# A change to a kernel

A Trainium2 kernel in raw Bass. Each change is traced through the code before it is run; then its result is given, and at the end why.

## The inputs

From the reference program:

~~~python
kernel_name = 'mk_xattn_ffn_d1_seqx_r2_94c7ef'
~~~

The reference program's inputs, by name, type and shape:

~~~text
x: float32 [16, 224, 512]
ctx_1024: float32 [16, 750, 512]
mask_BxS2_ik0: int32 [16, 750]
L0_xattn_Wq: float32 [512, 512]
L0_xattn_bq: float32 [512]
L0_xattn_Wk: float32 [512, 512]
L0_xattn_bk: float32 [512]
L0_xattn_Wv: float32 [512, 512]
L0_xattn_bv: float32 [512]
L0_xattn_Wo: float32 [512, 512]
L0_xattn_bo: float32 [512]
L0_ffn_w_gate: float32 [2048, 512]
L0_ffn_w_up: float32 [2048, 512]
L0_ffn_w_down: float32 [512, 2048]
~~~

## The kernel

This version passes the check below. Parts that the changes do not touch are left out, as marked.

~~~python
from contextlib import ExitStack
import concourse.bass as bass
from concourse import mybir
ALU = mybir.AluOpType
ACT = mybir.ActivationFunctionType
AX = mybir.AxisListType
F32 = mybir.dt.float32
F32R = mybir.dt.float32r
BF16 = mybir.dt.bfloat16
FP16 = mybir.dt.float16
I32 = mybir.dt.int32
P = 128
B, SQ, SK, H = 16, 224, 750, 512
NH, HD = 16, 32
INNER = 2048
KC = H // P
TOK = B * SQ
TILES = TOK // P
QT = SQ // 2
WIN = 192
CH = WIN // 2
STARTS = [SK - WIN, SK - 2 * WIN, SK - 3 * WIN, 0]
OVERLAP = 4 * WIN - SK
NWIN = len(STARTS)
UH = NH // 2
UNITS = B * NH // UH
RING = 4
VC = HD + 1
VP = 3 * VC
# ... lines 30 to 35 stand in the diff
EPS = 1e-5
NBLK = INNER // 512
IC = INNER // P
def at_least(eng, sem, value):
    if not isinstance(value, int) or value > 0:
        eng.wait_ge(sem, value)
def consts_phase(nc, c, d):
    with ExitStack() as ctx:
        sb = lambda n, s, t: ctx.enter_context(nc.sbuf_tensor(n, s, t))
        sem = lambda n: ctx.enter_context(nc.semaphore(n))
# ... lines 46 to 48 left out
        mask_w = sb("mask_w", [B, NWIN, WIN], F32)
        mbias = sb("mbias", [B, NWIN, WIN], F32R)
# ... lines 51 to 56 left out
        pm = ctx.enter_context(nc.psum_tensor("pm", [CH, NWIN * 2 * B], F32))
# ... lines 58 to 75 left out
        def _(pool):
# ... lines 77 to 80 left out
            nc.gpsimd.memset(c["half"][:], -0.5).then_inc(ident_ready, 1)
            nc.gpsimd.memset(c["ones"][:], 1.0).then_inc(ident_ready, 1)
        @block.vector
        def _(dve):
            dve.wait_ge(loaded, 96)
            dve.wait_ge(ident_ready, 3)
            nc.vector.tensor_copy(c["ident_bf"][:], c["ident"][:]).then_inc(finished, 1)
# ... lines 88 to 93 left out
            nc.vector.memset(mask_w[:, NWIN - 1, WIN - OVERLAP:WIN], 0.0).then_inc(chain, 1)
# ... lines 95 to 107 left out
        def _(pe):
# ... lines 109 to 111 left out
            for w in range(NWIN):
                for h in range(2):
                    at = (w * 2 + h) * B
                    nc.tensor.transpose(pm[:, at:at + B], mask_w[:, w, h * CH:(h + 1) * CH], c["ident"][0:B, 0:B])
            nc.tensor.transpose(pe_flag[:], early[:], c["ident"][0:B, 0:B])
# ... lines 117 to 122 left out
def split_weights_phase(nc, c, d, tag, names):
    with ExitStack() as ctx:
        raw = {n: ctx.enter_context(nc.sbuf_tensor(f"{tag}raw_{n}", [P, KC, H], F32)) for n in names}
        loaded = {n: ctx.enter_context(nc.semaphore(f"{tag}raw_loaded_{n}")) for n in names}
        hi_ready = ctx.enter_context(nc.semaphore(tag + "w_hi"))
        lo_ready = ctx.enter_context(nc.semaphore(tag + "w_lo"))
        block = ctx.enter_context(nc.Block())
        @block.sync
        def _(sp):
            for n in names:
                sp.dma_start(raw[n][:], d[n].rearrange("(c p) n -> p c n", p=P)).then_inc(loaded[n], 16)
        @block.scalar
        def _(act):
            for n in names:
                act.wait_ge(loaded[n], 16)
                nc.scalar.activation(c[n][:, 0], raw[n][:], ACT.Copy).then_inc(hi_ready, 1)
        @block.vector
        def _(dve):
            for k, n in enumerate(names):
                dve.wait_ge(hi_ready, k + 1)
                nc.vector.tensor_tensor(c[n][:, 1], raw[n][:], c[n][:, 0].bitcast(F32), ALU.subtract).then_inc(lo_ready, 1)
def ternary_phase(nc, c, d):
    mats = ["gate", "up", "down"]
    with ExitStack() as ctx:
# ... lines 147 to 153 stand in the diff
        inv = sb("inv", [P, 3], F32)
        tot = ctx.enter_context(nc.psum_tensor("tot", [P, 8], F32))
        pt = [ctx.enter_context(nc.psum_tensor(f"pt{i}", [P, 8, P], BF16)) for i in range(2)]
        loaded = [sem(f"f_loaded{m}") for m in range(3)]
        summed, totalled, chain = sem("f_summed"), sem("f_totalled"), sem("f_chain")
        scaled, rounded, turned, placed = sem("f_scaled"), sem("f_rounded"), sem("f_turned"), sem("f_placed")
        block = ctx.enter_context(nc.Block())
        GROUPS = 8
# ... lines 162 to 171 stand in the diff
            def place(m):
                for g in range(GROUPS):
                    act.wait_ge(turned, m * GROUPS + g + 1)
# ... lines 175 to 179 left out
                        a, h = g // 2, g % 2
                        dst = c["down"][:].rearrange("p i (o q) -> p o i q", q=P)[:, a, 8 * h:8 * h + 8]
                    nc.scalar.activation(dst, src, ACT.Copy).then_inc(placed, 1)
# ... lines 183 to 190 stand in the diff
            for m, name in enumerate(mats):
                dve.wait_ge(totalled, m + 1)
                nc.vector.tensor_scalar(c["wmean"][:, m:m + 1], tot[:, m:m + 1], 1.0 / (INNER * H), 1e-5,
                                        ALU.mult, ALU.max).then_inc(chain, 1)
# ... lines 195 to 201 stand in the diff
                dve.wait_ge(scaled, 2 * m + 2)
                if m:
                    dve.wait_ge(turned, m * GROUPS)
                nc.vector.tensor_scalar(tern[:], r[:], -MAGIC, None, ALU.add).then_inc(rounded, 1)
        @block.tensor
        def _(pe):
            for m, name in enumerate(mats):
                pe.wait_ge(summed, m + 1)
                nc.tensor.matmul(tot[:, m:m + 1], c["ones"][:], part[:, m:m + 1], start=True, stop=True).then_inc(totalled, 1)
                pe.wait_ge(rounded, m + 1)
                for g in range(GROUPS):
                    n = m * GROUPS + g
                    at_least(pe, placed, n - 1)
                    for k in range(8):
                        at = (g * 8 + k) * P
                        ins = nc.tensor.transpose(pt[g % 2][:, k, :], tern[:, at:at + P], c["ident_bf"][:])
                    ins.then_inc(turned, 1)
def kv_phase(nc, c, d, tag, windows, sems, done=0):
    S4 = 4 * CH
    steps = len(windows) * B // 2
    with ExitStack() as ctx:
        sb = lambda n, s, t: ctx.enter_context(nc.sbuf_tensor(tag + n, s, t))
        ps = lambda n, s, t: ctx.enter_context(nc.psum_tensor(tag + n, s, t))
        def sem(name):
            if name not in sems:
                sems[name] = nc.alloc_semaphore(name="kv_" + name)
            return sems[name]
        x = [sb(f"x{i}", [CH, H], F32) for i in range(4)]
        xT = [sb(f"xT{i}", [P, 2, KC, S4], F32R) for i in range(2)]
        kout = [sb(f"kout{i}", [P, 2, S4], F32R) for i in range(KC)]
        v32 = [sb(f"v32_{i}", [CH, H], F32) for i in range(2)]
        v1f = [sb(f"v1f_{i}", [CH, H], F32) for i in range(2)]
        vout = [sb(f"vout{i}", [CH, NH, 3, VC], BF16) for i in range(4)]
        pT = [ps(f"pT{i}", [P, KC, CH], F32) for i in range(2)]
        pK = [ps(f"pK{i}", [P, S4], F32) for i in range(4)]
        pV = [ps(f"pV{i}", [CH, H], F32) for i in range(2)]
        x_loaded = [sem(f"x_loaded{i}") for i in range(4)]
        turned, hi_ready, lo_ready = sem("turned"), sem("hi_ready"), sem("lo_ready")
# ... lines 240 to 246 left out
        def schedule(eng, step):
            per, nw = 2 * len(windows), len(windows)
            turns = steps // per
            def unit(i, k):
# ... lines 251 to 258 stand in the diff
            turn(turns - 1, last=True)
        @block.sync
        def _(sp):
            def load(n, par, pair, w):
                for j in range(4):
# ... lines 264 to 285 stand in the diff
            for j in range(4):
                sp.wait_ge(v_stored[j], 16 * (done + steps))
        @block.tensor
        def _(pe):
            def turn_rows(n, par, pair, w, j):
                pe.wait_ge(x_loaded[j], 16 * n + 16)
                at_least(pe, lo_ready, 4 * n + j - 1)
                for k in range(KC):
                    ins = nc.tensor.transpose(pT[j % 2][:, k, :], x[j][:, k * P:(k + 1) * P], c["ident"][0:CH, 0:CH])
                ins.then_inc(turned, 1)
            def keys(n, par, pair, w, m):
# ... lines 297 to 304 left out
            def values(n, par, pair, w, j):
                at_least(pe, v_taken, 4 * n + j - 1)
                for t, (a, b) in enumerate(((0, 0), (0, 1), (1, 0))):
                    for k in range(KC):
# ... lines 309 to 315 stand in the diff
                    if ahead:
                        turn_rows(*ahead, m)
                for j in range(4):
                    if now:
                        values(*now, j)
            schedule(pe, step)
        @block.scalar
        def _(act):
            def high_rows(n, par, pair, w, j):
# ... lines 325 to 327 left out
                nc.scalar.activation(xT[par][:, 0, :, j * CH:(j + 1) * CH], pT[j % 2][:], ACT.Copy).then_inc(hi_ready, 1)
            def high_keys(n, par, pair, w, m):
# ... lines 330 to 332 left out
            def masked_values(n, par, pair, w, j):
                act.wait_ge(v_ready, 4 * n + j + 1)
                at_least(act, v_rest, 4 * n + j - 1)
                nc.scalar.activation(v32[j % 2][:], pV[j % 2][:], ACT.Copy,
                                     scale=c["mask_col"][:, w, j % 2, bass.ds(2 * pair + j // 2, 1)]).then_inc(v_taken, 1)
            def middle_part(n, par, pair, w, j):
# ... lines 339 to 345 stand in the diff
                    if ahead:
                        high_rows(*ahead, m)
                if now:
                    for j in range(4):
                        masked_values(*now, j)
                        if j:
                            middle_part(*now, j - 1)
                    middle_part(*now, 3)
            schedule(act, step)
        @block.vector
        def _(dve):
            def low_rows(n, par, pair, w, j):
                if j == 0:
                    at_least(dve, v_ready, 4 * n - 4)
                dve.wait_ge(hi_ready, 4 * n + j + 1)
                nc.vector.tensor_tensor(xT[par][:, 1, :, j * CH:(j + 1) * CH], pT[j % 2][:],
                                        xT[par][:, 0, :, j * CH:(j + 1) * CH].bitcast(F32), ALU.subtract).then_inc(lo_ready, 1)
            def low_keys(n, par, pair, w, m):
                dve.wait_ge(k_hi, KC * n + m + 1)
                nc.vector.scalar_tensor_tensor(out=kout[m][:, 1, :], in0=pK[m][:], scalar=c["bk"][:, m:m + 1],
                                               in1=kout[m][:, 0, :].bitcast(F32), op0=ALU.add, op1=ALU.subtract).then_inc(k_lo, 1)
            def high_part(n, par, pair, w, j):
                dve.wait_ge(v_taken, 4 * n + j + 1)
# ... lines 369 to 375 stand in the diff
                    if ahead:
                        low_rows(*ahead, m)
                if now:
                    for j in range(4):
                        high_part(*now, j)
            schedule(dve, step)
        @block.gpsimd
        def _(pool):
# ... lines 384 to 386 left out
            pool.wait_ge(v_zeroed, 2 if done else 1)
            def rest(n, par, pair, w, j):
# ... lines 389 to 393 left out
                nc.gpsimd.tensor_copy(vout[j][:, :, 0, 0:1], c["mask_col"][:, w, j % 2, bass.ds(2 * pair + j // 2, 1)]
                                      .rearrange("k (a b) -> k a b", a=1).to_broadcast([CH, NH, 1])).then_inc(v_marked, 1)
            def low_part(n, par, pair, w, j):
                pool.wait_ge(v_mid, 4 * n + j + 1)
# ... lines 398 to 404 stand in the diff
                        if j:
                            low_part(*now, j - 1)
                    low_part(*now, 3)
            schedule(pool, step)
def q_phase(nc, c, d):
    NT = 512
    with ExitStack() as ctx:
        sb = lambda n, s, t: ctx.enter_context(nc.sbuf_tensor("q_" + n, s, t))
        ps = lambda n, s, t: ctx.enter_context(nc.psum_tensor("q_" + n, s, t))
        sem = lambda n: ctx.enter_context(nc.semaphore("q_" + n))
# ... lines 415 to 426 left out
        turned, hi_ready, lo_ready = sem("turned"), sem("hi_ready"), sem("lo_ready")
# ... lines 428 to 431 left out
        def schedule(eng, part):
            part(-2, 0, "n")
            part(-1, 1, "nt")
            part(0, 0, "ntm")
            with eng.Fori(0, (STEPS - 3) // 2) as i:
                part(2 * i + 1, 1, "ntm")
                part(2 * i + 2, 0, "ntm")
            part(STEPS - 2, 1, "tm")
            part(STEPS - 1, 0, "m")
        @block.sync
        def _(sp):
            def part(n, par, stages):
# ... lines 444 to 457 left out
        def _(pool):
            def part(n, par, stages):
                if "n" in stages:
                    pool.wait_ge(veps_ready, n + 3)
                    nc.gpsimd.tensor_tensor(rstd[:], veps[:], c["half"][:, 0:4], ALU.pow).then_inc(rstd_ready, 1)
            schedule(pool, part)
        @block.vector
        def _(dve):
# ... lines 466 to 483 left out
            def part(n, par, stages):
                for m in range(KC):
# ... lines 486 to 490 left out
                    if "t" in stages:
                        if m == 0:
                            at_least(dve, q_ready, KC * n)
                        dve.wait_ge(hi_ready, 4 * (n + 1) + m + 1)
# ... lines 495 to 501 left out
        def _(act):
            def part(n, par, stages):
                for m in range(KC):
# ... lines 505 to 508 left out
                    if "t" in stages:
# ... lines 510 to 512 left out
                        nc.scalar.activation(xT[1 - par][:, 0, :, m * P:(m + 1) * P], pT[m % 2][:], ACT.Copy).then_inc(hi_ready, 1)
            schedule(act, part)
        @block.tensor
        def _(pe):
            def part(n, par, stages):
                for m in range(KC):
# ... lines 519 to 527 left out
                    if "t" in stages:
                        pe.wait_ge(normed, 4 * (n + 1) + m + 1)
                        at_least(pe, lo_ready, 4 * (n + 1) + m - 1)
                        for k in range(KC):
                            ins = nc.tensor.transpose(pT[m % 2][:, k, :], xn[m][:, k * P:(k + 1) * P], c["ident"][:])
                        ins.then_inc(turned, 1)
            schedule(pe, part)
FAST, MAXIMA, WEIGHTS = range(3)
def attention_phase(nc, c, d, tag, mode, sems, acc=None):
    fast, maxima, weights = mode == FAST, mode in (FAST, MAXIMA), mode in (FAST, WEIGHTS)
    ring = RING if fast else 2
    PAIRS = UH // 2
    LOADS = 7
    held = PAIRS if fast else 2
    with ExitStack() as ctx:
        sb = lambda n, s, t: ctx.enter_context(nc.sbuf_tensor(tag + n, s, t))
        ps = lambda n, s, t: ctx.enter_context(nc.psum_tensor(tag + n, s, t))
        def sem(name):
            if maxima and not weights:
                return ctx.enter_context(nc.semaphore(tag + name))
# ... lines 548 to 555 stand in the diff
            vh = [sb(f"vh{i}", [CH, 2, UH, VP], BF16) for i in range(ring)]
            nm = [sb(f"nm{i}", [UH, 2, SQ], F32R) for i in range(ring)]
            p32 = [sb(f"p32_{i}", [CH, 2, 2 * SQ], F32) for i in range(held)]
            phi = [sb(f"phi{i}", [CH, 2, 2 * SQ], FP16) for i in range(held)]
            plo = [sb(f"plo{i}", [CH, 2, 2 * SQ], FP16) for i in range(held)]
            ou = [sb(f"ou{i}", [QT, 2 * UH, VC], F32) for i in range(2)]
            rs = [sb(f"rs{i}", [QT, 2 * UH], F32) for i in range(2)]
# ... lines 563 to 568 stand in the diff
            rows_turned, row_high, rows_split = sem("rows_turned"), sem("row_high"), sem("rows_split")
            v_loaded = [sem(f"v_loaded{i}") for i in range(ring)]
            rows_loaded = [sem(f"rows_loaded{i}") for i in range(ring)]
            e_ready, p_ready, hi_ready, lo_ready = sem("e_ready"), sem("p_ready"), sem("hi_ready"), sem("lo_ready")
            o_ready, o_taken, inverted, normed = sem("o_ready"), sem("o_taken"), sem("inverted"), sem("normed")
# ... lines 574 to 576 left out
        def unit(turn, slot):
            return (turn, slot, 2 * turn + slot // 2, 0)
        def back(turn, slot, k):
            if slot >= k:
                return unit(turn, slot - k)
            first = isinstance(turn, int) and turn == 0
            return None if first else unit(turn - 1, slot - k + ring)
        def schedule(eng, step):
            if fast:
# ... lines 586 to 591 left out
                for s in range(3):
                    step(*([None] * (s + 1)), *(unit(turns - 1, 3 - k) for k in range(3 - s)))
                return
            for w in range(NWIN):
# ... lines 596 to 598 left out
                        step(u if maxima else None, None, u if weights else None, None)
                both(0)
                with eng.Fori(1, B) as batch:
# ... lines 602 to 610 stand in the diff
                    at_least(sp, s_ready, UH * (n - ring + 1))
                rows = slice((s % 2) * UH * HD, (s % 2 + 1) * UH * HD)
                for r, part in enumerate((0, 1, 0)):
                    sp.dma_start(qh[s][r * HD:(r + 1) * HD, :, :].bitcast(F32),
                                 d["qT"][part, rows, bass.ds(b * SQ, SQ)].rearrange("(h d) t -> d h t", d=HD)).then_inc(loaded[s], 16)
                for r, part in enumerate((0, 0, 1)):
                    sp.dma_start(kh[s][r * HD:(r + 1) * HD, :, :].bitcast(F32),
                                 d["kT"][w, part, rows, bass.ds(b * WIN, WIN)].rearrange("(h d) t -> d h t", d=HD)).then_inc(loaded[s], 16)
                sp.dma_start(kh[s][ROWS:ROWS + 1, :, :].bitcast(F32),
                             d["mbias"][bass.ds(b, 1), w:w + 1, :].to_broadcast([1, UH, WIN])).then_inc(loaded[s], 16)
                if weights:
                    at_least(sp, o_ready, PAIRS * (n - ring + 1))
                    sp.dma_start(vh[s][:], d["v"][w, bass.ds(b, 1), :, (s % 2) * UH * VP:(s % 2 + 1) * UH * VP]
                                 .rearrange("a (c k) (h x) -> k (a c) h x", k=CH, x=VP)).then_inc(v_loaded[s], 16)
            def rows_in(turn, s, b, w):
                sp.wait_ge(rows_split, 2 * (ring * turn + s) + 2)
                for part in range(2):
                    sp.dma_start(qh[s][ROWS + 1 + part:ROWS + 2 + part, :, :].bitcast(F32),
                                 nm[s][:, part, :].bitcast(F32)).then_inc(rows_loaded[s], 16)
            def store(turn, s, b, w):
                sp.wait_ge(normed, ring * turn + s + 1 if fast else 2 * b + s + 1)
                sp.dma_start(d["o"][bass.ds(b * SQ, SQ), (s % 2) * UH * HD:(s % 2 + 1) * UH * HD].rearrange("(a q) x -> q a x", a=2),
                             on[s][:].rearrange("q a h x -> q a (h x)")).then_inc(o_stored[s], 16)
            if fast:
                def step(now, before, older):
                    if now:
                        load(*now)
                    if before:
                        rows_in(*before)
                    if older:
                        store(*older)
                turns = UNITS // ring
                for s in range(ring):
                    step(unit(0, s), back(0, s, 2), None)
                with sp.Fori(1, turns) as turn:
                    for s in range(ring):
                        step(unit(turn, s), back(turn, s, 2), unit(turn - 1, s))
                for s in range(ring):
                    step(None, unit(turns - 1, s + 2) if s < 2 else None, unit(turns - 1, s))
                for s in range(ring):
                    sp.wait_ge(o_stored[s], 16 * UNITS // ring)
            else:
                def unit_in_turn(now, last, before, old):
                    u = now or before
                    load(*u)
                    if weights:
                        rows_in(*u)
                        if u[3] == NWIN - 1:
                            store(*u)
                schedule(sp, unit_in_turn)
                if weights:
                    for s in range(ring):
                        sp.wait_ge(o_stored[s], 16 * UNITS // ring)
        @block.gpsimd
# ... lines 665 to 672 stand in the diff
                n = ring * turn + s
                for p in range(PAIRS):
                    pool.wait_ge(hi_ready, PAIRS * n + p + 1)
                    at_least(pool, o_ready, PAIRS * n + p - held + 1)
                    nc.gpsimd.tensor_tensor(plo[p % held][:], p32[p % held][:], phi[p % held][:], ALU.subtract).then_inc(lo_ready, 1)
            schedule(pool, lambda now, last, before, old: low_parts(*before) if before else None)
        @block.scalar
        def _(act):
            if not weights:
                return
            def exponentials(turn, s, b, w):
                n = ring * turn + s
                for p in range(PAIRS):
# ... lines 686 to 696 stand in the diff
                at_least(pe, max_done, UH * n + h - 1)
# ... lines 698 to 705 stand in the diff
                if p == 0:
                    pe.wait_ge(loaded[s], 16 * LOADS * turn + 16 * LOADS)
                    pe.wait_ge(rows_loaded[s], 32 * turn + 32)
# ... lines 709 to 717 stand in the diff
                if p == 0:
                    pe.wait_ge(v_loaded[s], 16 * turn + 16)
                pe.wait_ge(lo_ready, PAIRS * n + p + 1)
                at_least(pe, o_taken, PAIRS * n + p - 1)
                for k in range(2):
                    for q in range(2):
                        for x in range(2):
                            for half in range(2):
                                at = half * SQ + q * QT
                                src = (phi, plo)[x][p % held]
                                cols = VP if x == 0 else 2 * VC
                                ins = nc.tensor.matmul(pO[p % 2][:, 2 * k + q, 0:cols], src[:, k, at:at + QT],
# ... lines 730 to 753 stand in the diff
                        values(*before, p - 2)
                if before and not fast:
                    values(*before, 2)
                    values(*before, 3)
# ... lines 758 to 763 stand in the diff
                nc.vector.tensor_reduce(mx[s][:, :, h], pS[h % 2][:, 0:2 * WIN].rearrange("q (a k) -> q a k", a=2),
                                        AX.X, ALU.max, negate=True).then_inc(max_done, 1)
            def keep(turn, s, b, w):
                n = ring * turn + s
                dve.wait_ge(max_done, UH * n + UH)
                kept = acc["mx"][:, bass.ds(2 * b + s, 1), :]
                now = mx[s][:].rearrange("q a h -> q (a h)").rearrange("q (o x) -> q o x", o=1)
                if w == 0:
                    nc.vector.tensor_copy(kept, now).then_inc(chain, 1)
# ... lines 773 to 781 stand in the diff
                nc.vector.tensor_copy(nm[s][:, 0, at], row).then_inc(row_high, 1)
# ... lines 783 to 793 stand in the diff
                nc.vector.tensor_reduce(ou[s % 2][:, 4 * p:4 * p + 4, :], pO[p % 2][:].rearrange("q g (t x) -> q g x t", t=3),
                                        AX.X, ALU.add).then_inc(o_taken, 1)
            def normalise(turn, s, b, w):
                n = ring * turn + s
                dve.wait_ge(o_taken, PAIRS * n + PAIRS)
# ... lines 799 to 802 left out
                for q in range(2):
                    grouped = ou[s % 2][:].rearrange("q (h a) x -> q a h x", a=2)[:, q, :, 1:VC]
                    factor = r[:].rearrange("q (h a) -> q a h", a=2)[:, q, :].rearrange("q (h o) -> q h o", o=1)
                    ins = nc.vector.tensor_tensor(on[s][:, q], grouped, factor.to_broadcast([QT, UH, HD]), ALU.mult)
                ins.then_inc(normed, 1)
            def accumulate(turn, s, b, w):
                n = ring * turn + s
                dve.wait_ge(o_taken, PAIRS * n + PAIRS)
# ... lines 811 to 818 left out
                nc.vector.tensor_tensor(rs[s % 2][:], total[:, :, 0], c["ones"][0:QT, 0:2 * UH], ALU.mult).then_inc(acc_kept, 1)
# ... lines 820 to 825 left out
                for q in range(2):
                    grouped = total.rearrange("q (h a) x -> q a h x", a=2)[:, q, :, 1:VC]
                    factor = rs[s % 2][:].rearrange("q (h a) -> q a h", a=2)[:, q, :].rearrange("q (h o) -> q h o", o=1)
                    ins = nc.vector.tensor_tensor(on[s][:, q], grouped, factor.to_broadcast([QT, UH, HD]), ALU.mult)
                ins.then_inc(normed, 1)
            def fetch(turn, s, b, w):
                n = ring * turn + s
                nc.vector.tensor_copy(mx[s][:].rearrange("q a h -> q (a h)").rearrange("q (o x) -> q o x", o=1),
                                      acc["mx"][:, bass.ds(2 * b + s, 1), :]).then_inc(max_done, UH)
            def step(now, last, before, old):
                if not fast and weights:
                    fetch(*before)
                    split_rows(*before, 0)
                    split_rows(*before, 1)
                for p in range(PAIRS):
                    for q in range(2):
# ... lines 842 to 850 stand in the diff
                        normalise(*old)
                    if before and p == 3:
                        take(*before, 0)
                if now and not fast:
                    keep(*now)
                if before and not fast:
                    for p in range(1, PAIRS):
                        take(*before, p)
                    accumulate(*before)
            schedule(dve, step)
def ffn_phase(nc, c, d):
    with ExitStack() as ctx:
        sb = lambda n, s, t: ctx.enter_context(nc.sbuf_tensor("m_" + n, s, t))
        ps = lambda n, s, t: ctx.enter_context(nc.psum_tensor("m_" + n, s, t))
        sem = lambda n: ctx.enter_context(nc.semaphore("m_" + n))
# ... lines 866 to 901 left out
        CA, CB = 7, 8
# ... lines 903 to 916 left out
        def _(sp):
            def load(tile, par):
                at_least(sp, o_turned, tile - 1)
                sp.dma_start(o[par][:], d["o"][bass.ds(tile * P, P), :]).then_inc(o_loaded[par], 16)
                at_least(sp, x_biased, tile - 1)
                sp.dma_start(x[par][:], d["x"][bass.ds(tile * P, P), :]).then_inc(x_loaded[par], 16)
            def step(t, slot, stages):
                par, nxt = slot % 2, 1 - slot % 2
                if not isinstance(t, int) or 0 <= t < TILES - 2:
                    load(t + 2, par)
                if "c" in stages:
                    sp.wait_ge(y_ready, t)
                    sp.dma_start(d["out"][bass.ds((t - 1) * P, P), :], y[nxt][:]).then_inc(y_stored[nxt], 16)
# ... lines 930 to 935 left out
        def _(pool):
            def step(t, slot, stages):
                a, par, nxt = t + 1, slot % 2, 1 - slot % 2
                if "a" in stages:
                    pool.wait_ge(x_loaded[nxt], arrived(a, nxt))
                    at_least(pool, x1_ready, a - 1)
                    nc.gpsimd.tensor_tensor(xb[nxt][:], x[nxt][:], c["bvo"][:], ALU.add).then_inc(x_biased, 1)
                    pool.wait_ge(veps_ready, a + 1)
                    nc.gpsimd.tensor_tensor(rstd[:], veps[:], c["half"][:, 0:1], ALU.pow).then_inc(rstd_ready, 1)
            schedule(pool, step)
        @block.tensor
        def _(pe):
# ... lines 948 to 956 left out
            def turn_h(b, par, g):
# ... lines 958 to 963 left out
                for k in range(8):
                    at = (8 * g + k) * P
                    ins = nc.tensor.transpose(pH[:, k, :], hq[par][:, at:at + P], c["ident_bf"][:])
                ins.then_inc(h_turned, 1)
            def step(t, slot, stages):
                a, par, nxt = t + 1, slot % 2, 1 - slot % 2
                if "a" in stages:
                    pe.wait_ge(o_lo, a + 1)
                    at_least(pe, x1_ready, a)
                    for i, (u, v) in enumerate(((0, 0), (0, 1), (1, 0))):
                        for k in range(KC):
                            ins = nc.tensor.matmul(pX[:], oT[:, u, k, :], c["wo"][:, v, k, :],
                                                   start=(i == 0 and k == 0), stop=(i == 2 and k == KC - 1))
                    ins.then_inc(a_ready, 1)
                if "b" in stages:
                    block_of(t, par, 0)
                    block_of(t, par, 1)
                if "c" in stages:
                    turn_h(t - 1, nxt, 0)
                if "b" in stages:
                    block_of(t, par, 2)
                if "o" in stages:
                    pe.wait_ge(o_loaded[par], arrived(t + 2, par))
                    at_least(pe, o_lo, t + 2)
                    for k in range(KC):
                        ins = nc.tensor.transpose(pT[:, k, :], o[par][:, k * P:(k + 1) * P], c["ident"][:])
                    ins.then_inc(o_turned, 1)
                if "c" in stages:
                    turn_h(t - 1, nxt, 1)
                if "b" in stages:
                    block_of(t, par, 3)
                if "a" in stages:
                    pe.wait_ge(xq_ready, a + 1)
                    at_least(pe, h_placed, 2 * t)
                    for k in range(KC):
                        ins = nc.tensor.transpose(pH[:, k, :], xq[nxt][:, k * P:(k + 1) * P], c["ident_bf"][:])
                    ins.then_inc(xq_turned, 1)
                if "c" in stages:
                    pe.wait_ge(h_placed, 2 * t)
                    at_least(pe, y_ready, t - 1)
                    for k in range(IC):
                        ins = nc.tensor.matmul(pD[:], hqT[:, k, :], c["down"][:, k, :], start=(k == 0), stop=(k == IC - 1))
                    ins.then_inc(d_ready, 1)
            schedule(pe, step)
        @block.scalar
        def _(act):
# ... lines 1010 to 1013 left out
            def place_h(b, g):
# ... lines 1015 to 1017 left out
                nc.scalar.activation(hqT[:, 8 * g:8 * g + 8, :], pH[:], ACT.Copy).then_inc(h_placed, 1)
            def step(t, slot, stages):
                a, par, nxt = t + 1, slot % 2, 1 - slot % 2
                if "b" in stages:
                    gated(t, par, 0)
                    gated(t, par, 1)
                if "c" in stages:
                    place_h(t - 1, 0)
                if "b" in stages:
                    gated(t, par, 2)
                if "o" in stages:
                    act.wait_ge(o_turned, t + 3)
                    at_least(act, a_ready, t + 2)
                    nc.scalar.activation(oT[:, 0], pT[:], ACT.Copy).then_inc(o_hi, 1)
                if "c" in stages:
                    place_h(t - 1, 1)
                if "b" in stages:
                    gated(t, par, 3)
                if "a" in stages:
                    act.wait_ge(xq_turned, a + 1)
                    at_least(act, gu_ready, NBLK * (a - 1))
                    nc.scalar.activation(xqT[nxt][:], pH[:, 0:KC, :], ACT.Copy).then_inc(xq_placed, 1)
                if "b" in stages:
                    act.wait_ge(chain_b, CB * t + CB)
                    nc.scalar.activation(h[:], h[:], ACT.Copy, scale=hs[:, 1:2], bias=MAGIC).then_inc(h_scaled, 1)
            schedule(act, step)
        @block.vector
        def _(dve):
# ... lines 1046 to 1054 left out
            def moments(row, done):
# ... lines 1056 to 1058 left out
                dve.wait_ge(chain_a, done + 1)
                nc.vector.tensor_scalar(veps[:], mv[:, 1:2], EPS, None, ALU.add).then_inc(veps_ready, 1)
            def scaled(a, row, done):
                dve.wait_ge(rstd_ready, a + 1)
                nc.vector.tensor_scalar(xn[:], row[:], mv[:, 0:1], rstd[:], ALU.subtract, ALU.mult).then_inc(chain_a, 1)
                dve.wait_ge(chain_a, done + 2)
                nc.vector.tensor_reduce(amax[:], xn[:], AX.X, ALU.max, apply_absolute_value=True).then_inc(chain_a, 1)
            def quantised(a, nxt, done):
                dve.wait_ge(chain_a, done + 3)
                nc.vector.tensor_scalar(clip[:], amax[:], 1e-5, None, ALU.max).then_inc(chain_a, 1)
                dve.wait_ge(chain_a, done + 4)
                nc.vector.reciprocal(qs[:, 0:1], clip[:]).then_inc(chain_a, 1)
                nc.vector.tensor_scalar(gu[nxt][:], c["wmean"][:, 0:2], clip[:], 1.0 / 127.0, ALU.mult, ALU.mult).then_inc(chain_a, 1)
                dve.wait_ge(chain_a, done + 6)
                nc.vector.tensor_scalar(qs[:, 1:2], qs[:, 0:1], 127.0, None, ALU.mult).then_inc(chain_a, 1)
                dve.wait_ge(chain_a, done + 7)
# ... lines 1075 to 1077 left out
            def step(t, slot, stages):
# ... lines 1079 to 1099 left out
                if "b" in stages:
# ... lines 1101 to 1105 left out
                    done = CB * t + NBLK
                    dve.wait_ge(chain_b, done)
                    nc.vector.tensor_reduce(hmax[:, NBLK:NBLK + 1], hmax[:, 0:NBLK], AX.X, ALU.max).then_inc(chain_b, 1)
                    dve.wait_ge(chain_b, done + 1)
                    nc.vector.tensor_scalar(hclip[:], hmax[:, NBLK:NBLK + 1], gu[par][:, 1:2], 1e-5, ALU.mult, ALU.max).then_inc(chain_b, 1)
                    dve.wait_ge(chain_b, done + 2)
                    nc.vector.reciprocal(hs[:, 0:1], hclip[:]).then_inc(chain_b, 1)
                    nc.vector.tensor_scalar(dq[par][:], hclip[:], c["wmean"][:, 2:3], 1.0 / 127.0, ALU.mult, ALU.mult).then_inc(dq_ready, 1)
                    dve.wait_ge(chain_b, done + 3)
# ... lines 1115 to 1126 left out
def build(nc, d):
    c = {}
    with ExitStack() as ctx:
# ... lines 1130 to 1156 left out
        with nc.If(all_windows > 0):
            with ExitStack() as inner:
# ... lines 1159 to 1161 left out
                kv_phase(nc, c, d, "kvg_", [1, 2, 3], kv_sems, done=B // 2)
# ... lines 1163 to 1166 left out
def general_attention(nc, c, d, sems):
    with ExitStack() as ctx:
        acc = {"mx": ctx.enter_context(nc.sbuf_tensor("acc_mx", [QT, UNITS, 2 * UH], F32)),
               "o": ctx.enter_context(nc.sbuf_tensor("acc_o", [QT, UNITS, 2 * UH * VC], F32))}
# ... lines 1171 to 1195 left out
~~~

## The check

Each version is built for the chip and then run in the instruction-level simulator with its race detector on. The run must end, and the outputs must be finite and agree with the reference within bounds. A version can fail by a data race, a semaphore race, a deadlock, NaN or inf, wrong values, a read of memory that it has not written, or a refusal by the build. The simulator fills memory that was never written with NaN and refuses most reads of bytes that still belong to an earlier tile.

## Change 1, to the kernel above

~~~diff
--- before.py
+++ after.py
@@ -30,6 +30,7 @@
 OP = 3 * HD + 3
 ROWS = 3 * HD
 AUG = ROWS + 3
+FULL = 256
 SCALE = HD ** -0.5
 MASKED = -(2.0 ** 100)
 MAGIC = 12582912.0
@@ -147,7 +148,7 @@
         sb = lambda n, s, t: ctx.enter_context(nc.sbuf_tensor(n, s, t))
         sem = lambda n: ctx.enter_context(nc.semaphore(n))
         FREE = INNER * H // P
-        raw = [sb(f"ffn_raw{i}", [P, FREE], F32) for i in range(2)]
+        raw = [sb(f"ffn_raw{i}", [P, FREE], F32) for i in range(3)]
         tern = sb("tern", [P, FREE], BF16)
         junk = sb("junk", [P, FREE], BF16)
         part = sb("part", [P, 3], F32)
@@ -162,10 +163,8 @@
         @block.sync
         def _(sp):
             for m, name in enumerate(mats):
-                if m >= 2:
-                    sp.wait_ge(rounded, m - 1)
                 rows = d[name].shape[0] // P
-                sp.dma_start(raw[m % 2][:].rearrange("p (a n) -> p a n", a=rows),
+                sp.dma_start(raw[m][:].rearrange("p (a n) -> p a n", a=rows),
                              d[name].rearrange("(a p) n -> p a n", p=P)).then_inc(loaded[m], 16)
         @block.scalar
         def _(act):
@@ -183,8 +182,10 @@
             for m in range(3):
                 act.wait_ge(loaded[m], 16)
                 if m:
+                    act.wait_ge(summed, m)
+                nc.scalar.activation(junk[:], raw[m][:], ACT.Abs, accum_out=part[:, m:m + 1]).then_inc(summed, 1)
+                if m:
                     place(m - 1)
-                nc.scalar.activation(junk[:], raw[m % 2][:], ACT.Abs, accum_out=part[:, m:m + 1]).then_inc(summed, 1)
             place(2)
         @block.vector
         def _(dve):
@@ -195,7 +196,7 @@
                 dve.wait_ge(chain, 2 * m + 1)
                 nc.vector.reciprocal(inv[:, m:m + 1], c["wmean"][:, m:m + 1]).then_inc(chain, 1)
                 dve.wait_ge(chain, 2 * m + 2)
-                r = raw[m % 2]
+                r = raw[m]
                 nc.vector.tensor_scalar(r[:], r[:], inv[:, m:m + 1], 1.0, ALU.mult, ALU.min).then_inc(scaled, 1)
                 dve.wait_ge(scaled, 2 * m + 1)
                 nc.vector.tensor_scalar(r[:], r[:], -1.0, MAGIC, ALU.max, ALU.add).then_inc(scaled, 1)
@@ -251,8 +252,9 @@
                 return (per * i + k + done, k % 2, 2 * i + k // nw, windows[k % nw])
             def turn(i, last=False):
                 for k in range(per):
-                    step(unit(i, k), None if last and k == per - 1 else unit(i, k + 1) if k < per - 1 else unit(i + 1, 0))
-            step(None, unit(0, 0))
+                    step(unit(i, k), *(unit(i, k + f) if k + f < per else None if last else unit(i + 1, k + f - per)
+                                       for f in (1, 2)))
+            step(None, unit(0, 0), unit(0, 1))
             turn(0)
             with eng.Fori(0, turns - 2) as i:
                 turn(i + 1)
@@ -264,22 +266,26 @@
                     at_least(sp, turned, 4 * n + j - 3)
                     k0 = STARTS[w] + (j % 2) * CH
                     sp.dma_start(x[j][:], d["ctx"][bass.ds((2 * pair + j // 2) * SK + k0, CH), :]).then_inc(x_loaded[j], 16)
-            def store(n, par, pair, w):
+            def store_keys(n, par, pair, w):
                 for m in range(KC):
                     sp.wait_ge(k_lo, KC * n + m + 1)
                     for part in range(2):
                         sp.dma_start(d["kT"][w, part, m * P:(m + 1) * P, bass.ds(2 * WIN * pair, 2 * WIN)],
                                      kout[m][:, part, :].bitcast(F32)).then_inc(k_stored[m], 16)
+            def store_values(n, par, pair, w):
                 for j in range(4):
                     sp.wait_ge(v_split, 4 * n + j + 1)
                     h = j % 2
                     sp.dma_start(d["v"][w, bass.ds(2 * pair + j // 2, 1), h * CH:(h + 1) * CH, :].rearrange("a k n -> k (a n)"),
                                  vout[j][:].rearrange("k h t d -> k (h t d)")).then_inc(v_stored[j], 16)
-            def step(now, ahead):
-                if ahead:
-                    load(*ahead)
+            def step(now, ahead, beyond):
                 if now:
-                    store(*now)
+                    store_keys(*now)
+                if beyond:
+                    load(*beyond)
+                if now:
+                    store_values(*now)
+            load(done, 0, 0, windows[0])
             schedule(sp, step)
             for m in range(KC):
                 sp.wait_ge(k_stored[m], 32 * (done + steps))
@@ -309,7 +315,7 @@
                         ins = nc.tensor.matmul(pV[j % 2][:], xT[par][:, b, k, j * CH:(j + 1) * CH], c["wv"][:, a, k, :],
                                                start=(t == 0 and k == 0), stop=(t == 2 and k == KC - 1))
                 ins.then_inc(v_ready, 1)
-            def step(now, ahead):
+            def step(now, ahead, beyond):
                 for m in range(KC):
                     if now:
                         keys(*now, m)
@@ -339,7 +345,7 @@
                 act.wait_ge(v_rest, 4 * n + j + 1)
                 nc.scalar.activation(vout[j][:, :, 1, 1:VC], v1f[j % 2][:].rearrange("k (h d) -> k h d", d=HD),
                                      ACT.Copy).then_inc(v_mid, 1)
-            def step(now, ahead):
+            def step(now, ahead, beyond):
                 for m in range(KC):
                     if now:
                         high_keys(*now, m)
@@ -369,7 +375,7 @@
                 at_least(dve, v_stored[j], 16 * n)
                 nc.vector.tensor_copy(vout[j][:, :, 0, 1:VC],
                                       v32[j % 2][:].rearrange("k (h d) -> k h d", d=HD)).then_inc(v_high, 1)
-            def step(now, ahead):
+            def step(now, ahead, beyond):
                 for m in range(KC):
                     if now:
                         low_keys(*now, m)
@@ -398,7 +404,7 @@
                 pool.wait_ge(v_marked, 4 * n + j + 1)
                 nc.gpsimd.tensor_tensor(vout[j][:, :, 2, 1:VC], v1f[j % 2][:].rearrange("k (h d) -> k h d", d=HD),
                                         vout[j][:, :, 1, 1:VC], ALU.subtract).then_inc(v_split, 1)
-            def step(now, ahead):
+            def step(now, ahead, beyond):
                 if now:
                     for j in range(4):
                         rest(*now, j)
@@ -548,8 +554,10 @@
             if name not in sems:
                 sems[name] = nc.alloc_semaphore(name="a_" + name)
             return sems[name]
-        qh = [sb(f"qh{i}", [AUG, UH, SQ], F32R) for i in range(ring)]
-        kh = [sb(f"kh{i}", [AUG, UH, WIN], F32R) for i in range(ring)]
+        q_flat = [sb(f"qh{i}", [AUG, UH * SQ + FULL - SQ], F32R) for i in range(ring)]
+        k_flat = [sb(f"kh{i}", [AUG, UH * WIN + FULL - WIN], F32R) for i in range(ring)]
+        qh = [t[:, 0:UH * SQ].rearrange("r (h t) -> r h t", t=SQ) for t in q_flat]
+        kh = [t[:, 0:UH * WIN].rearrange("r (h t) -> r h t", t=WIN) for t in k_flat]
         mx = [sb(f"mx{i}", [QT, 2, UH], F32) for i in range(ring)]
         pS = [ps(f"pS{i}", [QT, 512], F32) for i in range(2)]
         if weights:
@@ -563,6 +571,7 @@
             on = [sb(f"on{i}", [QT, 2, UH, HD], F32) for i in range(ring)]
             pE = [ps(f"pE{i}", [CH, 2, 512], F32) for i in range(2)]
             pO = [ps(f"pO{i}", [QT, 4, VP], F32) for i in range(2)]
+        padded = sem("padded")
         ones_ready, s_ready, max_done, chain = sem("ones_ready"), sem("s_ready"), sem("max_done"), sem("chain")
         loaded = [sem(f"loaded{i}") for i in range(ring)]
         if weights:
@@ -602,9 +611,10 @@
                     both(batch)
         @block.sync
         def _(sp):
-            sp.wait_ge(ones_ready, 1)
             def load(turn, s, b, w):
                 n = ring * turn + s
+                if isinstance(turn, int) and turn == 0:
+                    sp.wait_ge(ones_ready, s + 1)
                 if weights:
                     at_least(sp, e_ready, PAIRS * (n - ring + 1))
                 else:
@@ -665,8 +675,7 @@
         def _(pool):
             for s in range(ring):
                 nc.gpsimd.memset(qh[s][ROWS:AUG, :, :].bitcast(F32), 1.0)
-                ins = nc.gpsimd.memset(kh[s][ROWS:AUG, :, :].bitcast(F32), 1.0)
-            ins.then_inc(ones_ready, 1)
+                nc.gpsimd.memset(kh[s][ROWS:AUG, :, :].bitcast(F32), 1.0).then_inc(ones_ready, 1)
             if not weights:
                 return
             def low_parts(turn, s, b, w):
@@ -686,11 +695,14 @@
                     act.wait_ge(e_ready, PAIRS * n + p + 1)
                     at_least(act, lo_ready, PAIRS * n + p - held + 1)
                     nc.scalar.activation(p32[p % held][:], pE[p % 2][:, :, 0:2 * SQ], ACT.Exp, scale=SCALE).then_inc(p_ready, 1)
+                    act.wait_ge(p_ready, PAIRS * n + p + 1)
+                    at_least(act, o_ready, PAIRS * n + p - held + 1)
+                    nc.scalar.activation(phi[p % held][:], p32[p % held][:], ACT.Copy).then_inc(hi_ready, 1)
             schedule(act, lambda now, last, before, old: exponentials(*before) if before else None)
         @block.tensor
         def _(pe):
-            pe.wait_ge(ones_ready, 1)
-            def scores(turn, s, b, w, h):
+            pe.wait_ge(padded, 1)
+            def scores(turn, s, b, w, h, last=None):
                 n = ring * turn + s
                 if h == 0:
                     pe.wait_ge(loaded[s], 16 * LOADS * turn + 16 * LOADS)
@@ -698,8 +710,11 @@
                 if fast and h in (4, 5):
                     at_least(pe, rows_split, 2 * (n - 1) + h - 3)
                 for q in range(2):
-                    ins = nc.tensor.matmul(pS[h % 2][:, q * WIN:(q + 1) * WIN], qh[s][0:ROWS + 1, h, q * QT:(q + 1) * QT],
-                                           kh[s][0:ROWS + 1, h, :], start=True, stop=True)
+                    ins = nc.tensor.matmul(pS[h % 2][:, q * WIN:q * WIN + FULL], qh[s][0:ROWS + 1, h, q * QT:(q + 1) * QT],
+                                           k_flat[s][0:ROWS + 1, h * WIN:h * WIN + FULL], start=True, stop=True,
+                                           skip_group_check=True)
+                if last:
+                    ins = rows(*last, h % 2)
                 ins.then_inc(s_ready, 1)
             def turned_scores(turn, s, b, w, p):
                 n = ring * turn + s
@@ -709,9 +724,10 @@
                 at_least(pe, p_ready, PAIRS * n + p - 1)
                 for k in range(2):
                     for half in range(2):
-                        ins = nc.tensor.matmul(pE[p % 2][:, k, half * SQ:(half + 1) * SQ],
-                                               kh[s][:, 2 * p + k, half * CH:(half + 1) * CH], qh[s][:, 2 * p + k, :],
-                                               start=True, stop=True)
+                        at = (2 * p + k) * SQ
+                        ins = nc.tensor.matmul(pE[p % 2][:, k, half * SQ:half * SQ + FULL],
+                                               kh[s][:, 2 * p + k, half * CH:(half + 1) * CH], q_flat[s][:, at:at + FULL],
+                                               start=True, stop=True, skip_group_check=True)
                 ins.then_inc(e_ready, 1)
             def values(turn, s, b, w, p):
                 n = ring * turn + s
@@ -730,24 +746,23 @@
                                                        vh[s][:, half, 2 * p + k, 0:cols], start=(x == 0 and half == 0),
                                                        stop=(x == 1 and half == 1), skip_group_check=True)
                 ins.then_inc(o_ready, 1)
-            def rows(turn, s, b, w, q, beside=False):
-                n = ring * turn + s
-                pe.wait_ge(max_done, UH * n + UH + (q + 1 if beside else 0))
+            def rows(turn, s, b, w, q):
+                n = ring * turn + s
+                pe.wait_ge(max_done, UH * n + UH)
                 at_least(pe, rows_split, 2 * (n - 1) + q + 1)
-                nc.tensor.transpose(pS[q][0:UH, 2 * WIN:2 * WIN + QT], mx[s][:, q, :],
-                                    c["ident"][0:QT, 0:QT]).then_inc(rows_turned, 1)
+                return nc.tensor.transpose(pS[q][0:UH, 2 * WIN:2 * WIN + QT], mx[s][:, q, :], c["ident"][0:QT, 0:QT])
             def step(now, last, before, old):
                 if not fast and weights:
-                    rows(*before, 0)
-                    rows(*before, 1)
+                    rows(*before, 0).then_inc(rows_turned, 1)
+                    rows(*before, 1).then_inc(rows_turned, 1)
                 for p in range(PAIRS):
                     if before:
                         turned_scores(*before, p)
                     for q in range(2):
-                        if last and p == 1:
-                            rows(*last, q, beside=now is not None)
                         if now:
-                            scores(*now, 2 * p + q)
+                            scores(*now, 2 * p + q, last if p == 1 else None)
+                        elif last and p == 1:
+                            rows(*last, q).then_inc(s_ready, 1)
                     if old and p < 2:
                         values(*old, p + 2)
                     if before and p >= 2:
@@ -758,6 +773,10 @@
             schedule(pe, step)
         @block.vector
         def _(dve):
+            for s in range(ring):
+                nc.vector.memset(q_flat[s][:, UH * SQ:].bitcast(F32), 0.0)
+                ins = nc.vector.memset(k_flat[s][:, UH * WIN:].bitcast(F32), 0.0)
+            ins.then_inc(padded, 1)
             def reduce(turn, s, b, w, h):
                 n = ring * turn + s
                 dve.wait_ge(s_ready, UH * n + h + 1)
@@ -773,9 +792,12 @@
                 else:
                     nc.vector.tensor_tensor(kept, kept, now, ALU.min).then_inc(chain, 1)
                 dve.wait_ge(chain, n + 1)
-            def split_rows(turn, s, b, w, q):
-                n = ring * turn + s
-                dve.wait_ge(rows_turned, 2 * n + q + 1)
+            def split_rows(turn, s, b, w, q, alone=True):
+                n = ring * turn + s
+                if not fast:
+                    dve.wait_ge(rows_turned, 2 * n + q + 1)
+                elif alone:
+                    dve.wait_ge(s_ready, UH * (n + 1) + q + 1)
                 at_least(dve, rows_loaded[s], 32 * turn)
                 at = slice(q * QT, (q + 1) * QT)
                 row = pS[q][0:UH, 2 * WIN:2 * WIN + QT]
@@ -783,11 +805,6 @@
                 dve.wait_ge(row_high, 2 * n + q + 1)
                 nc.vector.tensor_tensor(nm[s][:, 1, at], row, nm[s][:, 0, at].bitcast(F32),
                                         ALU.subtract).then_inc(rows_split, 1)
-            def high(turn, s, b, w, p):
-                n = ring * turn + s
-                dve.wait_ge(p_ready, PAIRS * n + p + 1)
-                at_least(dve, o_ready, PAIRS * n + p - held + 1)
-                nc.vector.tensor_copy(phi[p % held][:], p32[p % held][:]).then_inc(hi_ready, 1)
             def take(turn, s, b, w, p):
                 n = ring * turn + s
                 dve.wait_ge(o_ready, PAIRS * n + p + 1)
@@ -842,9 +859,7 @@
                         if now:
                             reduce(*now, 2 * p + q)
                         if last and p == 1:
-                            split_rows(*last, q)
-                    if before:
-                        high(*before, p)
+                            split_rows(*last, q, alone=now is None)
                     if old and p < 3:
                         take(*old, p + 1)
                     if old and p == 2:
~~~

### Trace

1. The hunks in order.
 - `FULL = 256`.
 - Ternary phase: `raw` grows from 2 to 3 tensors of [128, 8192] F32, the `rounded` wait on SP goes, and ACT takes the Abs pass before `place(m - 1)`.
 - kv `schedule` gains `beyond`. SP splits `store` and loads two units ahead. All five `step` definitions take a third argument.
 - Attention: `q_flat`/`k_flat` get pad columns, and semaphore `padded` is added. `ones_ready` counts per slot.
 - `phi` moves from DVE to ACT.
 - Matmuls into `pS` and `pE` are 256 wide.
 - `rows` follows the scores and is signalled by `s_ready`. `split_rows` loses its `rows_turned` wait in fast mode.

2. Ternary order. ACT runs Abs(0) (`summed` 1), waits 1, Abs(1) (2), `place(0)`, waits 2, Abs(2) (3), `place(1)`, `place(2)`. Can this lock? PE for m=0 needs `summed` 1 and `rounded` 1. Its group g=2 needs `placed` 1, which comes from `place(0)`, and Abs(1) before it needs only `loaded[1]` and `summed` 1. There is no cycle. Each `raw[m]` is filled once, so the removed SP wait guarded nothing that remains. DVE scales `raw[m]` after `totalled` m+1, which follows `summed` m+1, so the Abs read is over. PE writes `tot` column 1 only after the transposes of m=0, hence after `rounded` 1 and after the DVE read of `tot`.

3. Ternary space. `raw` is 3 × 32768 = 98304 bytes, `tern` and `junk` 16384 each, together 131072 per partition. The three ternary results at 16384 each give 180224. The Trainium skill puts usable space at about 208 KiB, 212992. What else is resident then (one split weight is 16384) is decided in left-out lines of `build`. The sum cannot be completed, and the printed lines show no overflow.

4. kv load distance. `load` for unit n waits `turned` 4n+j-3, which is exactly the transpose of row j of unit n-1. SP issues unit 0, then in the prologue unit 1 (`turned` 1..4, from PE turning unit 0). In step n it stores keys n, loads n+2 (needs `turned` up to 4n+8), then stores values n. PE turns n+1 between its keys in step n, from data that SP issued in step n-1. `high_part` of n waits on values stored for n-1, and the load ahead of that store needs only `turned` for n, done in PE step n-1. No cycle appears.

5. kv indices. With one window, per=2, turns=4. At k=0, f=2 gives unit(i+1,0). At k=1, f=2 gives unit(i+1,1). In the last turn both are None past the end. With three windows per=6, turns=4, and `done`=8 makes the first load wait for at most `turned` 32, the total of the first phase. The explicit `load(done, 0, 0, windows[0])` equals `unit(0, 0)`. The counts agree.

6. Pads. k: h=7 reads 1344..1600, and the width is 1536+64=1600. q: at=1568 ends at 1824, and the width is 1792+32=1824. Who writes the tails? The DVE memsets cover all 99 partitions, and the last increments `padded`, for which PE waits. The Trainium skill gives VectorE a strict FIFO. Heads below 7 read into the next head, covered by all seven loads (112), and for the turned scores by `rows_loaded`, whose DMAs span all heads. Fast-mode growth is 4 × (128+256) = 1536 bytes.

7. Is the Pool memset still ordered before PE, now that PE no longer waits on `ones_ready`? SP waits `ones_ready` s+1 before the DMAs of slot s, and PE waits `loaded[s]` before reading. That chain closes it. In the two-slot modes the first batch is `both(0)`. The unit's turn there stands in a left-out line, though an integer 0 is what that constant call suggests.

8. `pS` columns. q=0 writes 0..256, q=1 writes 192..448 and replaces the surplus 192..256. The skill states matmuls start and complete in program order. `start=True` overwrites, so the reduce of 0..384 is right. The surplus reaches 384..448, where the turned rows 384..496 lie. Can h=4 wipe them before the split? `at_least(pe, rows_split, 2 * (n - 1) + h - 3)` demands 2(n-1)+1 at h=4 and 2(n-1)+2 at h=5. Those are the splits of q=0 and q=1 for unit n-1, so the rows survive.

9. `pE` columns: 0..256 then 224..480, inside one 512-column bank per k. Exp reads 0..448. The `p_ready` wait of PAIRS*n+p-1 frees the buffer two pairs back, so no reader meets the wider write.

10. Bank sharing at h=2. `scores` waits `max_done` 8n+1 (reduce 0 done with bank 0), then `rows` waits 8(n-1)+8 = 8n, already met. The increment sits on the transpose, so DVE cannot enter bank 0 before it. `reduce` for h=2 waits `s_ready` 8n+3 and `split_rows(q=0)` follows it, so the omitted wait is implied. For h=3 the same holds in bank 1 with 8n+2 and 8n+4. At the tail, unit 31 has no `now`: PE adds 257 and 258 to `s_ready`, and DVE waits 8*32+1 and +2. Nothing else increments it.

11. `phi` on ACT. Exp(n,p) waits `lo_ready` 4n+p-held+1, so Pool has finished with the old `phi` and `p32`. The copy waits its own `p_ready` 4n+p+1, and `o_ready` for PE's old reads. Fast, held=4, p=2: it needs values(n-1,2), which PE issues at p=0 of this step. For p=3 it needs values(n-1,3), issued at p=1. Two-slot modes, held=2, p=2: it needs values(n,0), issued by PE after turned_scores(n,2), which needs only exp(n,0). Pool needs hi(n,0), already given. values(n,2) needs `o_taken` 4n+1, from DVE `take(0)` at p=3. The chain advances. FP16 output in SBUF is an ordinary ACT write, and `plo` is formed from the same `phi`.

12. WEIGHTS mode: `rows(...).then_inc(rows_turned, 1)` meets the DVE wait 2n+q+1. MAXIMA passes `last` as None and never calls `rows`. Both keep matched pairs.

13. The riskiest new access is the 256-wide score write over the turned rows in `pS`, closed by the `rows_split` wait at h=4 and 5. What stays open is the unseen SBUF total of the ternary phase with its extra 32 KiB. The forecast is that the version holds.

Verdict before the run: it passes the check (chance of passing: 77 in 100).

### Result

The version passed the check.

## Why change 1 passed

A near version failed with a data race:

~~~text
RaceCondition: Serialization hazard (Pool instruction with Q7 core 6 writing SBUF partitions 96-111 then Pool instruction with Q7 core 0 writing SBUF partitions 96-111): the earlier instruction is Pool instruction #119 and engine Pool is only synchronized with Pool instructions through #117 when the current instruction issues; two Q7 cores both reading, or both writing, the same 16 SBUF partitions at the same time can corrupt data and hang the Pool engine (seen on trn2 hardware). Make the Pool engine wait for the earlier instruction's completion before it issues the current one.
Earlier instruction:
[cut]
~~~

From that version to this one:

~~~diff
--- before.py
+++ after.py
@@ -572,4 +572,5 @@
             pE = [ps(f"pE{i}", [CH, 2, 512], F32) for i in range(2)]
             pO = [ps(f"pO{i}", [QT, 4, VP], F32) for i in range(2)]
+        padded = sem("padded")
         ones_ready, s_ready, max_done, chain = sem("ones_ready"), sem("s_ready"), sem("max_done"), sem("chain")
         loaded = [sem(f"loaded{i}") for i in range(ring)]
@@ -674,6 +675,4 @@
         def _(pool):
             for s in range(ring):
-                nc.gpsimd.memset(q_flat[s][:, UH * SQ:].bitcast(F32), 0.0)
-                nc.gpsimd.memset(k_flat[s][:, UH * WIN:].bitcast(F32), 0.0)
                 nc.gpsimd.memset(qh[s][ROWS:AUG, :, :].bitcast(F32), 1.0)
                 nc.gpsimd.memset(kh[s][ROWS:AUG, :, :].bitcast(F32), 1.0).then_inc(ones_ready, 1)
@@ -703,4 +702,5 @@
         @block.tensor
         def _(pe):
+            pe.wait_ge(padded, 1)
             def scores(turn, s, b, w, h, last=None):
                 n = ring * turn + s
@@ -774,4 +774,8 @@
         @block.vector
         def _(dve):
+            for s in range(ring):
+                nc.vector.memset(q_flat[s][:, UH * SQ:].bitcast(F32), 0.0)
+                ins = nc.vector.memset(k_flat[s][:, UH * WIN:].bitcast(F32), 0.0)
+            ins.then_inc(padded, 1)
             def reduce(turn, s, b, w, h):
                 n = ring * turn + s
~~~

The easiest place to break is the zero fill of the new pad columns. Here `nc.vector.memset(q_flat[s][:, UH * SQ:]...)` and its `k_flat` twin run on VectorE, `ins.then_inc(padded, 1)` follows the last, and `pe.wait_ge(padded, 1)` holds TensorE's first wide read.

The near version issued both fills on Pool. They span AUG = 99 partitions from 0, so core 6 writes 96-98. The ones fills `qh[s][ROWS:AUG...]` and `kh[s][ROWS:AUG...]` start at 96, so core 0, counted from that start, writes 96-98. The message names that pair: core 6 then core 0 on partitions 96-111, with no completion wait between. The likely pair is a `k_flat` fill and the following `qh` fill; the printed part of the message gives only numbers, #119 for the earlier instruction and #117 for the last one waited for. Different columns do not help, since the rule goes by the 16 partitions. That rule comes from the message. The Trainium skill's GPSIMD page adds that consecutive Pool instructions are no barrier between cores.

In this version the Pool fills of `attention_phase` all start at 96 and use core 0 alone; the later `plo` subtraction covers partitions 0-95, cores 0 to 5. The VectorE and Pool fills touch disjoint columns. The wide write in `pS` is kept safe by the `rows_split` wait at `h in (4, 5)`. No chip run is given.

The trace in hindsight. The forecast was right. Steps 6 and 8 carried it: step 6 found the writer of the tails and the `padded` wait, step 8 the `rows_split` guard on columns 384..448. The gap is an omission: step 7 ordered the Pool fills against SP and PE but never compared Pool cores between neighbouring Pool instructions, which is where the near version failed, and step 13 ranked the `pS` write as the riskiest access. Step 3 rested on left-out lines for the space total; the pass settles that doubt for the build. Step 7 also rested on a left-out line for the turn number in the two-slot modes; the pass shows no failure there in what the check ran.

To carry over. When a fill or other instruction is added on Pool, list for each unwaited neighbour the start partition and height, derive which core touches which 16 partitions, and compare; disjoint columns do not clear the pair.
